# A change to a kernel

A Trainium2 kernel in Tile for eight cores. Each change is traced through the code before it is run; then its result is given, and at the end why.

## The inputs

From the reference program:

~~~python
kernel_name = 'mk_adj_preln_d2_adj_r2_8f6950'
_drawn_inputs = setup_float32
def setup_float32(seed: int=0):
    np.random.seed(seed)
    _w = jnp.asarray
    def _rec_inputs():
        import jax
        import jax.numpy as jnp
        _gk = jax.random.key(0)
        x = -0.0005207 + 1.001 * jax.random.normal(jax.random.fold_in(_gk, 1), (2048, 128), jnp.float32)
        _a = jax.random.bernoulli(jax.random.fold_in(_gk, 2), 0.0078125, (2048, 2048))
        _af = _a.astype(jnp.float32)
        adj = _af
        return (x, adj)
    x, adj = _rec_inputs()
    def _L0_gnn_setup():
        import jax, jax.numpy as jnp
        import numpy as np
        N = 8192
        U = 128
        AVG_DEGREE = 32
        key = jax.random.key(0)
        kx, ka, kw = jax.random.split(key, 3)
        x = jax.random.normal(kx, (N, U), dtype=jnp.float32)
        adj = (jax.random.uniform(ka, (N, N)) < AVG_DEGREE / N).astype(jnp.float32)
        W = jax.random.normal(kw, (U, U), dtype=jnp.float32) * 0.05
        b = jnp.zeros((U,), dtype=jnp.float32)
        return {'x': x, 'adj': adj, 'W': W, 'b': b}
    _L0_gnn_all = _L0_gnn_setup()
    _L0_gnn_in = {k: v for k, v in _L0_gnn_all.items() if k in ('W', 'b')}
    del _L0_gnn_all
    def _L1_gnn_setup():
        import jax, jax.numpy as jnp
        import numpy as np
        N_NODE = 2048
        N_FEA_IN = 128
        N_FEA_OUT = 128
        key = jax.random.key(0)
        k_x, k_a, k_w, k_att = jax.random.split(key, 4)
        stdv_w = 1.0 / np.sqrt(N_FEA_OUT)
        stdv_a = 1.0 / np.sqrt(2 * N_FEA_OUT)
        X = jax.random.normal(k_x, (N_NODE, N_FEA_IN), dtype=jnp.float32)
        A = jax.random.uniform(k_a, (N_NODE, N_NODE), dtype=jnp.float32)
        W = jax.random.uniform(k_w, (N_FEA_IN, N_FEA_OUT), minval=-stdv_w, maxval=stdv_w, dtype=jnp.float32)
        a = jax.random.uniform(k_att, (1, 2 * N_FEA_OUT), minval=-stdv_a, maxval=stdv_a, dtype=jnp.float32)
        return {'X': X, 'A': A, 'W': W, 'a': a}
    _L1_gnn_all = _L1_gnn_setup()
    _L1_gnn_in = {k: v for k, v in _L1_gnn_all.items() if k in ('W', 'a')}
    del _L1_gnn_all
    return {'x': x, 'adj': adj, 'L0_gnn_W': _L0_gnn_in['W'], 'L0_gnn_b': _L0_gnn_in['b'], 'L1_gnn_W': _L1_gnn_in['W'], 'L1_gnn_a': _L1_gnn_in['a']}
def setup_float32(seed=0):
    import zlib
    import numpy as np
    out = dict(_drawn_inputs(seed))
    spreads = {'L0_gnn_b': (0.0, 0.1)}
    factors = {'L1_gnn_a': 6.568}
    for name, (base, spread) in spreads.items():
        noise = np.random.default_rng([zlib.crc32(name.encode()), seed]).standard_normal(out[name].shape)
        drawn = base * np.exp(spread * noise) if base else spread * noise
        out[name] = jnp.asarray(drawn.astype(out[name].dtype))
    for name, factor in factors.items():
        out[name] = (out[name] * factor).astype(out[name].dtype)
    return out
def setup_inputs():
    return {k: jnp.asarray(v).astype(jnp.bfloat16) for k, v in setup_float32(0).items()}
~~~

## The kernel

This version passes the check below.

~~~python
import concourse.bass as bass
from concourse import mybir
from concourse.masks import make_identity
P = 128
R = 8
BF = mybir.dt.bfloat16
F32 = mybir.dt.float32
ACT = mybir.ActivationFunctionType
ALU = mybir.AluOpType
ENG = mybir.EngineType
AX = mybir.AxisListType
G = [list(range(8))]
CORES = ("core_a", "core_b", "hbm")
def input_shard_spec():
    return {"x": (CORES, None), "adj": (CORES, None)}
def kernel(tc, ins, outs):
    nc = tc.nc
    out = outs[0]
    with tc.sbuf_pool(name="main", bufs=1) as pool, tc.psum_pool(name="ps", bufs=1) as psp:
        def sb(shape, dt, name):
            return pool.tile(shape, dt, name=name)
        def rot(shape, dt, tag, bufs, name):
            return pool.tile(shape, dt, tag=tag, bufs=bufs, name=name)
        banks = {"tp": 2, "vy": 2, "num": 4}
        def ps(shape, dt, tag, name):
            return psp.tile(shape, dt, tag=tag, bufs=banks[tag], name=name)
        NO = 4
        PO = P // NO
        h1_all = [sb([P, R, P], BF, f"h1_all{a}") for a in range(2)]
        x1_all = [sb([P, R, P], BF, f"x1_all{a}") for a in range(2)]
        e_all = sb([1, R, 256], BF, "e_all")
        s_all = sb([P, R, 6], F32, "s_all")
        xw_all = sb([P, R, 2, P], BF, "xw_all")
        y_all = [sb([P, R, P], BF, f"y_all{a}") for a in range(2)]
        o_all = [sb([PO, R, 256], BF, f"o_all{h}") for h in range(NO)]
        shared = [*h1_all, *x1_all, e_all, s_all, xw_all, *y_all, *o_all]
        with tc.collective(
            replica_groups=G, shared_outs=[t[:] for t in shared], sems=len(shared)
        ) as cc, tc.manual_schedule(engines={ENG.PE, ENG.DVE, ENG.Activation, ENG.Pool, ENG.SP}):
            sem_of = {id(t): cc.sems[n] for n, t in enumerate(shared)}
            def gather(dst, src, pat):
                sem = sem_of[id(dst)]
                inc = cc.remote_dma_broadcast_einops(dst[:], src, remote_sem=sem, repeat=pat)
                cc.wait_inc(sem, inc, acquire=[dst[:]])
            nc.scalar.preload_act_table_set("natural_log_exp_and_others")
            x_sb = sb([P, 2, P], BF, "x_sb")
            nc.sync.dma_start(out=x_sb[:], in_=ins["x"][:, :].rearrange("(p a) f -> p a f", a=2))
            adj_v = ins["adj"][:, :].rearrange("(p a) k -> p a k", a=2)
            adj_sb = [sb([P, 2, 512], BF, f"adj_sb{q}") for q in range(4)]
            for c in range(2):
                nc.scalar.dma_start(out=adj_sb[0][:, c, :], in_=adj_v[:, c, :512])
            for q in range(1, 4):
                eng = nc.scalar if q % 2 == 0 else nc.sync
                eng.dma_start(out=adj_sb[q][:], in_=adj_v[:, :, q * 512:(q + 1) * 512])
            w0 = sb([P, P], BF, "w0")
            nc.sync.dma_start(out=w0[:], in_=ins["L0_gnn_W"][:, :])
            brow = sb([1, P], BF, "brow")
            nc.sync.dma_start(out=brow[:], in_=ins["L0_gnn_b"][:].unsqueeze(0))
            w1x = sb([P, P + 2], BF, "w1x")
            nc.sync.dma_start(out=w1x[:, :P], in_=ins["L1_gnn_W"][:, :])
            a_bc = sb([P, 2, P], BF, "a_bc")
            nc.sync.dma_start(out=a_bc[:].rearrange("p t f -> p (t f)"), in_=ins["L1_gnn_a"][0, :].partition_broadcast(P))
            ident = sb([P, P], BF, "ident")
            make_identity(nc, ident[:])
            junk_in = sb([P, 512], BF, "junk_in")
            nc.vector.memset(junk_in[:], 0.0)
            ones_sq = sb([P, P], BF, "ones_sq")
            nc.vector.memset(ones_sq[:], 1.0)
            eps = sb([P, 1], F32, "eps")
            nc.vector.memset(eps[:], 1e-5)
            tiny = sb([P, 1], F32, "tiny")
            nc.vector.memset(tiny[:], 1e-12)
            warm_n = [0]
            def warm(n):
                w = ps([P, 512], F32, "num", f"warm{warm_n[0]}")
                warm_n[0] += 1
                for _ in range(n):
                    nc.tensor.matmul(w[:], junk_in[:, :P], junk_in[:], start=True, stop=True)
            class Norm:
                def __init__(self, src, dst, tag, dt):
                    self.src, self.dst = src, dst
                    self.st = sb([P, 6], F32, f"st_{tag}")
                    self.mv = sb([P, 2], F32, f"mv_{tag}")
                    self.lv = sb([P, 1], F32, f"lv_{tag}")
                    self.rs = sb([P, 1], F32, f"rs_{tag}")
                    self.u = sb([P, P], dt, f"u_{tag}")
                def stats(self):
                    nc.vector.bn_stats(self.st[:], self.src)
                def aggr(self):
                    nc.vector.bn_aggr(self.mv[:], self.st[:])
                    nc.scalar.activation(self.lv[:], self.mv[:, 1:2], ACT.Ln, bias=eps[:])
                    nc.scalar.activation(self.rs[:], self.lv[:], ACT.Exp, scale=-0.5)
                def center(self):
                    nc.vector.tensor_scalar(self.u[:], self.src, self.mv[:, 0:1], 0.0, ALU.subtract, ALU.max)
                def scale(self):
                    nc.vector.tensor_scalar(self.dst, self.u[:], self.rs[:], None, ALU.mult)
            h1 = [sb([P, P], BF, f"h1_{a}") for a in range(2)]
            n1 = [Norm(x_sb[:, a, :], h1[a][:], f"l0{a}", BF) for a in range(2)]
            n1[0].stats()
            n1[1].stats()
            n1[0].aggr()
            n1[1].aggr()
            n1[0].center()
            n1[0].scale()
            gather(h1_all[0], h1[0][:], "R p f -> S p R f")
            n1[1].center()
            n1[1].scale()
            gather(h1_all[1], h1[1][:], "R p f -> S p R f")
            nc.scalar.preload_act_table_set("silu_and_others")
            at = [sb([P, 2, 2, P], BF, f"at{n}") for n in range(8)]
            def at_k(kt):
                return at[kt // 2][:, kt % 2, :, :].rearrange("p c i -> p (c i)")
            def a_transpose(q):
                src = adj_sb[q][:].rearrange("i c (r p a) -> i c r a p", r=2, a=2)
                for r in range(2):
                    tp = ps([P, 2, 2, P], BF, "num", f"tp{q}{r}")
                    for c in range(2):
                        for ka in range(2):
                            nc.tensor.transpose(tp[:, ka, c, :], src[:, c, r, ka, :], ident[:])
                    if r == 0:
                        nc.vector.tensor_copy(at[2 * q][:], tp[:])
                    else:
                        nc.scalar.activation(at[2 * q + 1][:], tp[:], ACT.Copy)
            class Gnn:
                def __init__(self, tag, feat):
                    self.tag, self.feat = tag, feat
                    self.ng = [ps([P, P], F32, "tp", f"ng_{tag}{c}") for c in range(2)]
                    self.v = [ps([P, P], F32, "vy", f"v_{tag}{c}") for c in range(2)]
                    self.count = [0, 0]
                def bias(self):
                    for c in range(2):
                        nc.tensor.matmul(self.v[c][:], ones_sq[0:1, :], brow[:], start=True, stop=False)
                def mm(self, c, kts):
                    for kt in kts:
                        self.count[c] += 1
                        nc.tensor.matmul(self.ng[c][:], self.feat[kt % 2][:, kt // 2, :], at[kt // 2][:, kt % 2, c, :],
                                         start=self.count[c] == 1, stop=self.count[c] == 16)
                def evac(self, c):
                    ngs = sb([P, P], BF, f"ngs_{self.tag}{c}")
                    if c == 0:
                        nc.scalar.activation(ngs[:], self.ng[c][:], ACT.Copy)
                    else:
                        nc.vector.tensor_copy(ngs[:], self.ng[c][:])
                    self.ngs = ngs
                def project(self, c):
                    nc.tensor.matmul(self.v[c][:], self.ngs[:], w0[:], start=False, stop=True)
            EVEN, ODD = range(0, 16, 2), range(1, 16, 2)
            warm(6)
            g1 = Gnn("g1", h1_all)
            a_transpose(0)
            a_transpose(1)
            a_transpose(2)
            for c in range(2):
                g1.mm(c, [0, 2, 4, 6])
            a_transpose(3)
            g1.bias()
            for c in range(2):
                g1.mm(c, [1, 3, 5, 7, 8, 10])
            g1.mm(0, [9, 11, 12, 13, 14, 15])
            g1.evac(0)
            g1.mm(1, [9, 11, 12, 13, 14, 15])
            x1 = [sb([P, P], BF, f"x1_{a}") for a in range(2)]
            def silu1(a):
                nc.scalar.activation(x1[a][:], g1.v[a][:], ACT.Silu)
                gather(x1_all[a], x1[a][:], "R p f -> S p R f")
            g1.project(0)
            silu1(0)
            g1.evac(1)
            g1.project(1)
            silu1(1)
            warm(6)
            wtmp = [sb([P, P], F32, f"wtmp{t}") for t in range(2)]
            wcr = sb([P, 2], F32, "wcr")
            for t in range(2):
                nc.vector.tensor_tensor(wtmp[t][:], w1x[:, :P], a_bc[:, t, :], ALU.mult)
            for t in range(2):
                nc.vector.reduce_sum(wcr[:, t:t + 1], wtmp[t][:], axis=AX.X)
            nc.vector.tensor_copy(w1x[:, P:P + 2], wcr[:])
            wrep = sb([P, P], BF, "wrep")
            nc.vector.tensor_scalar(wrep[:], ones_sq[:], wcr[:, 1:2], None, ALU.mult)
            g2 = Gnn("g2", x1_all)
            g2.bias()
            g2.mm(0, EVEN)
            g2.mm(1, EVEN)
            g2.mm(0, ODD)
            g2.evac(0)
            g2.mm(1, ODD[:4])
            g2.project(0)
            g2.mm(1, ODD[4:])
            x2 = [sb([P, P], F32, f"x2_{a}") for a in range(2)]
            xr = [sb([P, P], F32, f"xr_{a}") for a in range(2)]
            h2 = [sb([P, P], BF, f"h2_{a}") for a in range(2)]
            n2 = [Norm(xr[a][:], h2[a][:], f"l1{a}", F32) for a in range(2)]
            def add_x(a):
                nc.vector.tensor_tensor(xr[a][:], x2[a][:], x_sb[:, a, :], ALU.add)
            nc.scalar.activation(x2[0][:], g2.v[0][:], ACT.Silu)
            g2.evac(1)
            g2.project(1)
            nc.scalar.activation(x2[1][:], g2.v[1][:], ACT.Silu)
            nc.scalar.preload_act_table_set("natural_log_exp_and_others")
            warm(5)
            add_x(0)
            n2[0].stats()
            add_x(1)
            n2[0].aggr()
            n2[1].stats()
            n2[0].center()
            n2[1].aggr()
            n2[0].scale()
            n2[1].center()
            n2[1].scale()
            tp2 = [ps([P, P], BF, "tp", f"tp2_{a}") for a in range(2)]
            h2t = [sb([P, P], BF, f"h2t{a}") for a in range(2)]
            ep = [ps([1, P], F32, "vy", f"ep{a}") for a in range(2)]
            sp = ps([P, 2, 2], F32, "num", "sp")
            e_own = sb([1, 2, P], BF, "e_own")
            for a in range(2):
                nc.tensor.transpose(tp2[a][:], h2[a][:], ident[:])
                nc.vector.tensor_copy(h2t[a][:], tp2[a][:])
            for a in range(2):
                nc.tensor.matmul(ep[a][:], w1x[:, P:P + 1], h2t[a][:], start=True, stop=True)
                nc.tensor.matmul(sp[:, a, :], h2t[a][:], w1x[:, P:P + 2], start=True, stop=True)
                nc.scalar.activation(e_own[:, a, :], ep[a][:], ACT.Exp, scale=0.99)
            gather(e_all, e_own[:].rearrange("p a i -> p (a i)"), "R p i -> S p R i")
            s_own = sb([P, 6], F32, "s_own")
            nc.scalar.activation(s_own[:, 0:2], sp[:, :, 1], ACT.Exp)
            nc.scalar.activation(s_own[:, 2:4], sp[:, :, 1], ACT.Exp, scale=0.01)
            nc.scalar.activation(s_own[:, 4:6], sp[:, :, 0], ACT.Exp, scale=0.99)
            gather(s_all, s_own[:], "R p i -> S p R i")
            xwp = ps([P, 2, P], F32, "tp", "xwp")
            rp = ps([P, 2, P], F32, "tp", "rp")
            for a in range(2):
                nc.tensor.matmul(xwp[:, a, :], h2t[a][:], w1x[:, :P], start=True, stop=True)
            for a in range(2):
                nc.tensor.matmul(rp[:, a, :], wrep[:], h2t[a][:], start=True, stop=True)
            xw = sb([P, 2, P], BF, "xw")
            nc.vector.tensor_copy(xw[:], xwp[:])
            gather(xw_all, xw[:], "R p a f -> S p R a f")
            sr = sb([P, 256], BF, "sr")
            nc.scalar.activation(sr[:], rp[:].rearrange("p a i -> p (a i)"), ACT.Exp, scale=0.99)
            warm(3)
            ebc = [sb([P, 512], BF, f"ebc{c}") for c in range(4)]
            e_flat = e_all[:].rearrange("p r i -> p (r i)")
            def e_spread(c):
                if c == 0:
                    eb = [ps([P, 256], F32, "vy", f"eb0{h}") for h in range(2)]
                    for h in range(2):
                        nc.tensor.matmul(eb[h][:], ones_sq[0:1, :], e_flat[:, h * 256:h * 256 + 256], start=True, stop=True)
                    nc.vector.tensor_copy(ebc[0][:, :256], eb[0][:])
                    nc.scalar.activation(ebc[0][:, 256:], eb[1][:], ACT.Copy)
                    return
                eb = ps([P, 512], F32, "tp", f"eb{c}")
                nc.tensor.matmul(eb[:], ones_sq[0:1, :], e_flat[:, c * 512:(c + 1) * 512], start=True, stop=True)
                nc.scalar.activation(ebc[c][:], eb[:], ACT.Copy)
            dts = [[sb([P, 512], BF, f"d{c}_{k}") for k in range(16)] for c in range(4)]
            def make_d(c, kts):
                for kt in kts:
                    r, a = kt // 2, kt % 2
                    cuts = [(0, 256), (256, 512)] if (c, kt) == (0, 0) else [(0, 512)]
                    for lo, hi in cuts:
                        nc.vector.tensor_scalar(dts[c][kt][:, lo:hi], ebc[c][:, lo:hi], s_all[:, r, a:a + 1],
                                                s_all[:, r, 2 + a:3 + a], ALU.mult, ALU.max)
            dns = {}
            def make_dn(r):
                dns[r] = rot([P, 2, 256], BF, "dn", 3, f"dn{r}")
                for a in range(2):
                    nc.vector.tensor_scalar(dns[r][:, a, :], sr[:], s_all[:, r, 4 + a:5 + a], 1.0, ALU.mult, ALU.max)
            nums = {}
            atts = {}
            def full(r):
                return r, (0, 1), 0, 256
            def half(r, h, js=(0, 1)):
                return r, js, h * P, P
            def num_tile(u):
                r, js, i0, w = u
                nums[u] = ps([P, len(js), w], F32, "num", f"num{r}_{i0}_{js[0]}")
            def num_mm(u, kt):
                r, js, i0, w = u
                for n, a in enumerate(js):
                    j0 = (r % 2) * 256 + a * P
                    nc.tensor.matmul(nums[u][:, n, :], dts[r // 2][kt][:, j0:j0 + P], at_k(kt)[:, i0:i0 + w],
                                     start=(kt == 0 and n == 0), stop=kt == 15, skip_group_check=True)
            def make_rc(u):
                r, js, i0, w = u
                t = f"{len(js)}x{w}"
                lg = rot([P, len(js), w], F32, f"lg{t}", 2, f"lg{r}_{i0}_{js[0]}")
                nc.scalar.activation(lg[:], nums[u][:], ACT.Ln, bias=tiny[:])
                rc = rot([P, len(js), w], BF, f"rc{t}", 3, f"rc{r}_{i0}_{js[0]}")
                nc.scalar.activation(rc[:], lg[:], ACT.Exp, scale=-1.0)
                nums[u] = rc
            def make_att(u):
                r, js, i0, w = u
                atts[u] = rot([P, len(js), w], BF, f"att{len(js)}x{w}", 3, f"att{r}_{i0}_{js[0]}")
                nc.vector.tensor_tensor(atts[u][:], dns[r][:, js[0]:js[-1] + 1, i0:i0 + w], nums[u][:], ALU.mult)
            def y_mm(u):
                r, js, i0, w = u
                for off in range(0, w, P):
                    c2 = (i0 + off) // P
                    for n, a in enumerate(js):
                        nc.tensor.matmul(yps[c2][:], atts[u][:, n, off:off + P], xw_all[:, r, a, :],
                                         start=(r == 0 and a == 0), stop=(r == 7 and a == 1), skip_group_check=True)
            e_spread(0)
            e_spread(1)
            num_tile(full(0))
            num_tile(full(1))
            make_d(0, range(16))
            for kt in range(16):
                if kt == 2:
                    e_spread(2)
                    e_spread(3)
                for r in range(2):
                    num_mm(full(r), kt)
            deg = sb([P, 8], F32, "deg")
            for q in range(4):
                for c in range(2):
                    junk = rot([P, 512], BF, "junk", 2, f"junk{q}{c}")
                    nc.scalar.activation(junk[:], adj_sb[q][:, c, :], ACT.Copy, accum_out=deg[:, c * 4 + q:c * 4 + q + 1])
            yps = [ps([P, P], F32, "vy", f"yp{c2}") for c2 in range(2)]
            def num_unit(u):
                num_tile(u)
                for kt in range(16):
                    num_mm(u, kt)
            def finish(u):
                make_rc(u)
                make_att(u)
                y_mm(u)
            make_d(1, range(16))
            num_unit(full(2))
            make_dn(0)
            finish(full(0))
            make_dn(1)
            finish(full(1))
            make_d(2, range(8))
            num_unit(full(3))
            make_dn(2)
            finish(full(2))
            make_d(2, range(8, 16))
            num_unit(full(4))
            make_dn(3)
            finish(full(3))
            make_d(3, range(8))
            num_unit(full(5))
            make_dn(4)
            finish(full(4))
            make_d(3, range(8, 16))
            degs = sb([P, 2], F32, "degs")
            nc.vector.reduce_sum(degs[:], deg[:].rearrange("p (c q) -> p c q", c=2), axis=AX.X)
            ysc = sb([P, 2], F32, "ysc")
            nc.vector.scalar_tensor_tensor(ysc[:], degs[:], 0.0, s_own[:, 2:4], ALU.is_gt, ALU.mult)
            num_unit(half(6, 0))
            make_dn(5)
            finish(full(5))
            make_dn(6)
            make_dn(7)
            num_unit(half(7, 0))
            finish(half(6, 0))
            num_unit(half(6, 1))
            finish(half(7, 0))
            y_own = [sb([P, P], BF, f"y_own{a}") for a in range(2)]
            def send_y(c2):
                nc.vector.tensor_scalar(y_own[c2][:], yps[c2][:], ysc[:, c2:c2 + 1], None, ALU.mult)
                gather(y_all[c2], y_own[c2][:], "R p f -> S p R f")
            send_y(0)
            last = [half(7, 1, (a,)) for a in range(2)]
            num_unit(last[0])
            finish(half(6, 1))
            num_unit(last[1])
            hp = [ps([P, P], F32, "tp", f"hp{c2}") for c2 in range(2)]
            def h_mm(c2, a):
                for r in range(R):
                    nc.tensor.matmul(hp[c2][:], at[r][:, a, c2, :], y_all[a][:, r, :],
                                     start=(r == 0 and a == 0), stop=(r == 7 and a == 1))
            finish(last[0])
            h_mm(0, 0)
            h_mm(1, 0)
            finish(last[1])
            send_y(1)
            o_own = sb([P, 2, P], BF, "o_own")
            for c2 in range(2):
                h_mm(c2, 1)
                nc.vector.tensor_tensor(o_own[:, c2, :], hp[c2][:], xr[c2][:], ALU.add)
            ov = out[:, :].rearrange("(r p a) f -> p r (a f)", r=R, p=P)
            for h in range(NO):
                gather(o_all[h], o_own[PO * h:PO * h + PO].rearrange("p a f -> p (a f)"), "R p f -> S p R f")
                eng = nc.sync if h % 2 == 0 else nc.scalar
                eng.dma_start(out=ov[PO * h:PO * h + PO], in_=o_all[h][:])
~~~

## The check

Each version is built for the chip and then run in the instruction-level simulator with its race detector on. The run must end, and the outputs must be finite and agree with the reference within bounds. A version can fail by a data race, a semaphore race, a deadlock, NaN or inf, wrong values, a read of memory that it has not written, or a refusal by the build. The simulator fills memory that was never written with NaN and refuses most reads of bytes that still belong to an earlier tile. Tile gives a tile its slot at its first write; tiles of one tag take their slots in the order in which the code first writes them, while other ready work may be reordered; a deadlock over slots is found when the kernel is built.

## Change 1, to the kernel above

~~~diff
--- before.py
+++ after.py
@@ -52,14 +52,6 @@
             for q in range(1, 4):
                 eng = nc.scalar if q % 2 == 0 else nc.sync
                 eng.dma_start(out=adj_sb[q][:], in_=adj_v[:, :, q * 512:(q + 1) * 512])
-            w0 = sb([P, P], BF, "w0")
-            nc.sync.dma_start(out=w0[:], in_=ins["L0_gnn_W"][:, :])
-            brow = sb([1, P], BF, "brow")
-            nc.sync.dma_start(out=brow[:], in_=ins["L0_gnn_b"][:].unsqueeze(0))
-            w1x = sb([P, P + 2], BF, "w1x")
-            nc.sync.dma_start(out=w1x[:, :P], in_=ins["L1_gnn_W"][:, :])
-            a_bc = sb([P, 2, P], BF, "a_bc")
-            nc.sync.dma_start(out=a_bc[:].rearrange("p t f -> p (t f)"), in_=ins["L1_gnn_a"][0, :].partition_broadcast(P))
             ident = sb([P, P], BF, "ident")
             make_identity(nc, ident[:])
             junk_in = sb([P, 512], BF, "junk_in")
@@ -86,8 +78,11 @@
                     self.u = sb([P, P], dt, f"u_{tag}")
                 def stats(self):
                     nc.vector.bn_stats(self.st[:], self.src)
-                def aggr(self):
+                def aggr(self, on_pool=False):
                     nc.vector.bn_aggr(self.mv[:], self.st[:])
+                    if on_pool:
+                        nc.gpsimd.tensor_scalar(self.rs[:], self.mv[:, 1:2], 1e-5, -0.5, ALU.add, ALU.pow)
+                        return
                     nc.scalar.activation(self.lv[:], self.mv[:, 1:2], ACT.Ln, bias=eps[:])
                     nc.scalar.activation(self.rs[:], self.lv[:], ACT.Exp, scale=-0.5)
                 def center(self):
@@ -107,6 +102,15 @@
             n1[1].scale()
             gather(h1_all[1], h1[1][:], "R p f -> S p R f")
             nc.scalar.preload_act_table_set("silu_and_others")
+            w0 = sb([P, P], BF, "w0")
+            nc.vector.memset(w0[:1, :1], 0.0)
+            nc.sync.dma_start(out=w0[:], in_=ins["L0_gnn_W"][:, :])
+            brow = sb([1, P], BF, "brow")
+            nc.sync.dma_start(out=brow[:], in_=ins["L0_gnn_b"][:].unsqueeze(0))
+            w1x = sb([P, P + 2], BF, "w1x")
+            nc.sync.dma_start(out=w1x[:, :P], in_=ins["L1_gnn_W"][:, :])
+            a_bc = sb([P, 2, P], BF, "a_bc")
+            nc.sync.dma_start(out=a_bc[:].rearrange("p t f -> p (t f)"), in_=ins["L1_gnn_a"][0, :].partition_broadcast(P))
             at = [sb([P, 2, 2, P], BF, f"at{n}") for n in range(8)]
             def at_k(kt):
                 return at[kt // 2][:, kt % 2, :, :].rearrange("p c i -> p (c i)")
@@ -149,16 +153,14 @@
             g1 = Gnn("g1", h1_all)
             a_transpose(0)
             a_transpose(1)
+            a_transpose(3)
             a_transpose(2)
             for c in range(2):
-                g1.mm(c, [0, 2, 4, 6])
-            a_transpose(3)
+                g1.mm(c, [0, 2, 4, 6, 12, 14])
+            g1.mm(0, [1, 3, 5, 7, 13, 15, 8, 10, 9, 11])
+            g1.evac(0)
             g1.bias()
-            for c in range(2):
-                g1.mm(c, [1, 3, 5, 7, 8, 10])
-            g1.mm(0, [9, 11, 12, 13, 14, 15])
-            g1.evac(0)
-            g1.mm(1, [9, 11, 12, 13, 14, 15])
+            g1.mm(1, [1, 3, 5, 7, 13, 15, 8, 10, 9, 11])
             x1 = [sb([P, P], BF, f"x1_{a}") for a in range(2)]
             def silu1(a):
                 nc.scalar.activation(x1[a][:], g1.v[a][:], ACT.Silu)
@@ -168,7 +170,9 @@
             g1.evac(1)
             g1.project(1)
             silu1(1)
-            warm(6)
+            g2 = Gnn("g2", x1_all)
+            g2.bias()
+            warm(5)
             wtmp = [sb([P, P], F32, f"wtmp{t}") for t in range(2)]
             wcr = sb([P, 2], F32, "wcr")
             for t in range(2):
@@ -178,15 +182,12 @@
             nc.vector.tensor_copy(w1x[:, P:P + 2], wcr[:])
             wrep = sb([P, P], BF, "wrep")
             nc.vector.tensor_scalar(wrep[:], ones_sq[:], wcr[:, 1:2], None, ALU.mult)
-            g2 = Gnn("g2", x1_all)
-            g2.bias()
             g2.mm(0, EVEN)
             g2.mm(1, EVEN)
             g2.mm(0, ODD)
             g2.evac(0)
-            g2.mm(1, ODD[:4])
+            g2.mm(1, ODD)
             g2.project(0)
-            g2.mm(1, ODD[4:])
             x2 = [sb([P, P], F32, f"x2_{a}") for a in range(2)]
             xr = [sb([P, P], F32, f"xr_{a}") for a in range(2)]
             h2 = [sb([P, P], BF, f"h2_{a}") for a in range(2)]
@@ -198,14 +199,14 @@
             g2.project(1)
             nc.scalar.activation(x2[1][:], g2.v[1][:], ACT.Silu)
             nc.scalar.preload_act_table_set("natural_log_exp_and_others")
-            warm(5)
+            warm(9)
             add_x(0)
             n2[0].stats()
             add_x(1)
-            n2[0].aggr()
+            n2[0].aggr(True)
             n2[1].stats()
             n2[0].center()
-            n2[1].aggr()
+            n2[1].aggr(True)
             n2[0].scale()
             n2[1].center()
             n2[1].scale()
@@ -238,17 +239,14 @@
             gather(xw_all, xw[:], "R p a f -> S p R a f")
             sr = sb([P, 256], BF, "sr")
             nc.scalar.activation(sr[:], rp[:].rearrange("p a i -> p (a i)"), ACT.Exp, scale=0.99)
-            warm(3)
+            warm(5)
             ebc = [sb([P, 512], BF, f"ebc{c}") for c in range(4)]
             e_flat = e_all[:].rearrange("p r i -> p (r i)")
+            eb0 = [ps([P, 256], F32, "vy", f"eb0{h}") for h in range(2)]
             def e_spread(c):
                 if c == 0:
-                    eb = [ps([P, 256], F32, "vy", f"eb0{h}") for h in range(2)]
                     for h in range(2):
-                        nc.tensor.matmul(eb[h][:], ones_sq[0:1, :], e_flat[:, h * 256:h * 256 + 256], start=True, stop=True)
-                    nc.vector.tensor_copy(ebc[0][:, :256], eb[0][:])
-                    nc.scalar.activation(ebc[0][:, 256:], eb[1][:], ACT.Copy)
-                    return
+                        nc.tensor.matmul(eb0[h][:], ones_sq[0:1, :], e_flat[:, h * 256:h * 256 + 256], start=True, stop=True)
                 eb = ps([P, 512], F32, "tp", f"eb{c}")
                 nc.tensor.matmul(eb[:], ones_sq[0:1, :], e_flat[:, c * 512:(c + 1) * 512], start=True, stop=True)
                 nc.scalar.activation(ebc[c][:], eb[:], ACT.Copy)
@@ -256,10 +254,12 @@
             def make_d(c, kts):
                 for kt in kts:
                     r, a = kt // 2, kt % 2
-                    cuts = [(0, 256), (256, 512)] if (c, kt) == (0, 0) else [(0, 512)]
-                    for lo, hi in cuts:
-                        nc.vector.tensor_scalar(dts[c][kt][:, lo:hi], ebc[c][:, lo:hi], s_all[:, r, a:a + 1],
-                                                s_all[:, r, 2 + a:3 + a], ALU.mult, ALU.max)
+                    if (c, kt) == (0, 0):
+                        pieces = [(dts[c][kt][:, h * 256:h * 256 + 256], eb0[h][:]) for h in range(2)]
+                    else:
+                        pieces = [(dts[c][kt][:], ebc[c][:])]
+                    for dst, e in pieces:
+                        nc.vector.tensor_scalar(dst, e, s_all[:, r, a:a + 1], s_all[:, r, 2 + a:3 + a], ALU.mult, ALU.max)
             dns = {}
             def make_dn(r):
                 dns[r] = rot([P, 2, 256], BF, "dn", 3, f"dn{r}")
@@ -358,7 +358,7 @@
             finish(half(7, 0))
             y_own = [sb([P, P], BF, f"y_own{a}") for a in range(2)]
             def send_y(c2):
-                nc.vector.tensor_scalar(y_own[c2][:], yps[c2][:], ysc[:, c2:c2 + 1], None, ALU.mult)
+                nc.scalar.activation(y_own[c2][:], yps[c2][:], ACT.Copy, scale=ysc[:, c2:c2 + 1])
                 gather(y_all[c2], y_own[c2][:], "R p f -> S p R f")
             send_y(0)
             last = [half(7, 1, (a,)) for a in range(2)]
~~~

### Trace

1. The diff, in its order.
 - The loads of `w0`, `brow`, `w1x`, `a_bc` leave the head of the kernel.
 - `Norm.aggr` gains `on_pool`: one `nc.gpsimd.tensor_scalar` (add 1e-5, pow -0.5) from `mv` into `rs`.
 - The four loads return after the `h1` gathers, with `nc.vector.memset(w0[:1, :1], 0.0)` in front.
 - `a_transpose(3)` goes before `a_transpose(2)`; the `g1.mm` lists, `g1.evac(0)` and `g1.bias()` are reordered.
 - `g2 = Gnn(...)` and `g2.bias()` move ahead of `warm(5)` (tags "tp", "vy").
 - `g2.mm(1, ODD)` becomes whole, before `g2.project(0)`.
 - `warm` counts change (tag "num"), and the layer-1 norms call `aggr(True)`.
 - `eb0` (two "vy" tiles) is hoisted; `e_spread(0)` now also takes the common "tp" path.
 - `make_d(0, kt 0)` reads `eb0` from PSUM.
 - `send_y` scales on ScalarE instead of VectorE.

2. The moved loads. Does any reader precede the new place? `w0` is first read in `project`, `brow` in `g1.bias()`, `w1x` and `a_bc` in the `wtmp` products; all are written later in the text, under the same names. The new memset writes one bf16 element of `w0` on VectorE, then `nc.sync.dma_start(out=w0[:]...` overwrites it. That is a write after write on one tile, which Tile turns into a DMA wait on VectorE. The memset sits after `n1[1].scale()`, which needs only `x_sb` and the ScalarE Ln/Exp pair. `x_sb` is loaded on the sync queue ahead of the waiting `w0` load, so no cycle forms. Every byte of `w0` is still loaded.

3. `a_bc` fills [128, 256], `brow` [1, 128], and `w1x[:, :P]` columns 0..127; columns 128 and 129 come later from `wcr`. The lines that fill them are unchanged.

4. The Pool rsqrt. Are its operands legal? `mv[:, 1:2]` and `rs` are F32 [128, 1] tiles in SBUF, and both scalars are immediates, so the Trainium skill's ban on GpSimd touching PSUM is not met. The value is (var + 1e-5)^-0.5, the same as Exp(-0.5 Ln(var + 1e-5)); the base is positive, so no NaN arises. Whether pow is available on this engine is not stated by the Trainium skill; nothing printed forbids it.

5. Its order: `bn_aggr` on VectorE writes `mv`, Pool reads it and writes `rs`, and `scale()` on VectorE reads `rs`. Tile sees all three accesses. `center()` only reads `mv` beside Pool, and these two reads do not race. Pool's last earlier work is the `x1` gathers, on which `x2` depends anyway; a Pool wait for them therefore blocks nothing that they need. The `lv` tiles of the two layer-1 norms are now neither written nor read, so no NaN is fetched from them.

6. Transposes and `at`. `a_transpose(3)` fills `at[6]`, `at[7]`, covering kt 12..15; `a_transpose(2)` fills `at[4]`, `at[5]`, covering kt 8..11. Tag "num" has four slots and takes warm0 and then eight transpose tiles, each drained by VectorE or ScalarE. The fifth tile reuses warm0's slot after its matmuls finish. Later ones wait for copies that depend only on transposes already issued. No circular wait appears.

7. `g1` counts. For c=0: kt 0, 2, 4, 6, 12, 14 make six, then 1, 3, 5, 7, 13, 15, 8, 10, 9, 11 make ten: sixteen in all, each once. Start falls on kt 0 and stop on kt 11. c=1 has the same list. Both groups stay open together, but `ng` tiles take separate "tp" slots, each its own bank, so one clear does not touch the other. Even kt reads `h1_all[0]`, odd kt `h1_all[1]`, as `feat[kt % 2]` says.

8. `evac` stores `self.ngs`. Could `project(0)` use the c=1 copy? The order is `evac(0)`, bias, `mm(1)`, `project(0)`, `silu1(0)`, `evac(1)`, `project(1)`; the c=0 copy is still current. Bias opens `v[c]` with start, and `project` adds with start=False. For `g2`, `evac(0)`, `mm(1, ODD)`, `project(0)`, then `evac(1)` keeps the same property, with eight even and eight odd kts per column.

9. `g2.bias()` early. "vy" holds two slots, occupied by `v_g10` and `v_g11`. Their last readers are the Silu activations in `silu1(0)` and `silu1(1)`, both written before the new bias. TensorE waits on ScalarE, and ScalarE on `project(1)`, which precedes bias on TensorE. It closes. `ng_g2` takes "tp" after `evac(0)` and `evac(1)` of `g1`.

10. `e_spread`. "vy" order is `ep0`, `ep1`, `eb00`, `eb01`, then `yp0`, `yp1`; names are distinct from `eb0`..`eb3`. `ep` tiles are released by the Exp writes of `e_own`, on which `e_all` depends. "tp" order is `xwp`, `rp`, `eb0`, `eb1`, `eb2`, `eb3`, `hp0`, `hp1`: `eb0` waits for the `xw` copy, `eb1` for `sr`, `eb2` for the Copy of `eb0`. All those readers are issued earlier.

11. Does `ebc[0]` still get all 512 columns? The removed `return` lets c=0 reach the full matmul over `e_flat[:, 0:512]`, which is 2 KiB F32, exactly one bank, and the Copy fills `ebc[0]`. `make_d(0, 0)` reads `eb0[0]` and `eb0[1]` into columns 0..255 and 256..511. This is one PSUM tensor input with SBUF pointer scalars and a bf16 SBUF output; the Trainium skill allows one tensor input from PSUM and does not count pointer scalars. Each value is 1.0 times a bf16, so it equals `ebc`. `yps` is first written by `y_mm(full(0))`, which waits for release of the `eb0` slots after kt 0's reads; those precede every `num` result.

12. `send_y`. Copy with `scale=ysc[:, c2:c2+1]`: the Trainium skill gives ACTIVATE a per-partition [128, 1] pointer scale and puts copy in every set. `ysc` is written from `degs` long before. `send_y(0)` follows `finish(half(7, 0))`, whose Ln and Exp are ahead on ScalarE, so its wait for `y_mm` resolves. `yps[1]` continues in another bank. `send_y(1)` follows `finish(last[1])` likewise.

13. `warm(9)` and the others each use one "num" tile without a reader, released by its matmuls; `sp` and `num0`, `num1` follow in order. This ends cleanly.

14. Weighing: no ordering, coverage or slot fault has been found. The riskiest new access is kt 0's VectorE read of `eb0` in "vy", closed by the slot release before `yps` is written. The residual doubts are the Pool pow and the pointer scale on Copy at build time. The forecast is a pass.

Verdict before the run: it passes the check (chance of passing: 85 in 100).

### Result

The version was refused by the build.

~~~text
AssertionError: tensor_scalar on nc.gpsimd: op0=add and op1=pow must each be one of bypass, add, subtract, mult, max, min, is_equal, is_gt, is_ge, is_le, is_lt, the Pool engine's TENSOR_SCALAR op set (neuron-cc: NCC_IXCG966 "Instruction engine check failed (Pool)"; a bit-vector op pair is a Vector-engine-only form there, NCC_IBIR766). not_equal and the bit-vector ops run on nc.vector.tensor_scalar; divide, pow, mod and abs_max on neither engine's tensor_scalar
~~~

## Trying a fix

The build refuses `nc.gpsimd.tensor_scalar` with op0=add and op1=pow: its Pool set runs from bypass to is_lt and holds no pow, and the message adds that divide, pow, mod and abs_max are on neither engine's `tensor_scalar`. Only the line that the change put under `if on_pool:` has that pair, and `n2[0].aggr(True)` is the first call to reach it; `n2[1].aggr(True)` would be next. A repair has to supply (var + 1e-5)^-0.5 in `rs` from legal operations. Moving the line to `nc.vector` would be refused too. Add and mult alone would need an iteration whose start suits every row's variance, which nothing printed bounds. The Ln and Exp pair is still in `aggr`, so both norms return to it; the rest of the change stays.

~~~diff
--- before.py
+++ after.py
@@ -79,9 +79,6 @@
                 def stats(self):
                     nc.vector.bn_stats(self.st[:], self.src)
-                def aggr(self, on_pool=False):
+                def aggr(self):
                     nc.vector.bn_aggr(self.mv[:], self.st[:])
-                    if on_pool:
-                        nc.gpsimd.tensor_scalar(self.rs[:], self.mv[:, 1:2], 1e-5, -0.5, ALU.add, ALU.pow)
-                        return
                     nc.scalar.activation(self.lv[:], self.mv[:, 1:2], ACT.Ln, bias=eps[:])
                     nc.scalar.activation(self.rs[:], self.lv[:], ACT.Exp, scale=-0.5)
@@ -204,8 +201,8 @@
             n2[0].stats()
             add_x(1)
-            n2[0].aggr(True)
+            n2[0].aggr()
             n2[1].stats()
             n2[0].center()
-            n2[1].aggr(True)
+            n2[1].aggr()
             n2[0].scale()
             n2[1].center()
~~~

No pow is left in the kernel. The layer-1 norms use the instructions that passed before: `eps` is filled, `lv` is written before it is read, and the natural_log_exp set is preloaded after the last Silu. Space and slot counts do not grow. Later lines may hide a second fault, since the build stopped here: the pointer `scale` on `ACT.Copy` in `send_y` and the PSUM reads of `eb0` are untried. Both look legal, so a pass is likely. Chance of passing: 84 in 100.

The patched version passed the check.

The run confirms that the patched version builds and passes in the simulator; it was not run on a chip. It also passes with the untried lines that the forecast named, the pointer `scale` in `send_y` and the reads of `eb0`. The patch cures the fault. It gives up the Pool part of the change: the layer-1 norms take their Ln and Exp on ScalarE again. It does not test whether another Pool instruction could supply the power.

## Why change 1 failed

The rule comes from the message: the operations of a `tensor_scalar` are checked against the set of the engine that issues it; the refusal names the two operations and no operand's memory, shape or dtype. Before the change the layer-1 norms took the root through ScalarE's Ln and Exp, and each `tensor_scalar` in the printed kernel was issued on VectorE with subtract, mult or max, so none of these lines asked for an operation that the build refuses.

On a chip. The build refuses this version, so no program exists and nothing reaches a chip.

The trace in hindsight. Step 4 is the step that went wrong. It looked at the right line and settled memory, shape and the sign of the base. On the operation itself it wrote that "nothing printed forbids it" and moved on, which closes the question on the absence of a rule. What was assumed is that a member of `AluOpType` is accepted by `tensor_scalar` on this engine.

The printed code could raise the doubt: every other `tensor_scalar` in the kernel runs on `nc.vector` with subtract, max or mult, so neither the engine nor the operation had a precedent there. The list itself is not printed before the message. Step 14 did name the Pool pow as a residual doubt, yet called the `eb0` read the riskiest new access and kept 85.

The recounts of steps 7 and 10 hold: sixteen kts per column, and the "tp" and "vy" orders as written. The patched version keeps those changes and passes.

To carry over. When a change moves arithmetic to a `tensor_scalar` on GpSimd, check each ALU operation against the set that this instruction accepts on that engine, apart from operand memory and dtype; `pow` is refused there and on VectorE's `tensor_scalar` as well.
